# A change to a kernel

A Trainium2 kernel in raw Bass. Each change is traced through the code before it is run; then its result is given, and at the end why.

## The inputs

From the reference program:

~~~python
kernel_name = 'mk_gnn_ffn_d2_gnn_r32_20dd61'
~~~

The reference program's inputs, by name, type and shape:

~~~text
x: float32 [3125, 256]
src: int32 [53125]
dst: int32 [53125]
edge_attr_4: float32 [53125, 4]
edge_attr_8: float32 [53125, 8]
node_vec1: float32 [3125, 1]
L0_gnn_eps: float32 [1]
L0_gnn_W1: float32 [256, 512]
L0_gnn_b1: float32 [512]
L0_gnn_W2: float32 [512, 256]
L0_gnn_b2: float32 [256]
L0_gnn_gamma: float32 [256]
L0_gnn_beta: float32 [256]
L0_ffn_gate_w: float32 [256, 16]
L0_ffn_gate_b: float32 [16]
L0_ffn_w1: float32 [16, 256, 512]
L0_ffn_b1: float32 [16, 512]
L0_ffn_w2: float32 [16, 512, 256]
L0_ffn_b2: float32 [16, 256]
L0_ffn_gamma: float32 [256]
L0_ffn_beta: float32 [256]
L1_gnn_sc_w0: float32 [64, 64]
L1_gnn_sc_w1: float32 [64, 64]
L1_gnn_lin1_w0: float32 [64, 64]
L1_gnn_lin1_w1: float32 [64, 64]
L1_gnn_fc_w1: float32 [8, 64]
L1_gnn_fc_w2: float32 [64, 256]
L1_gnn_lin2_w00: float32 [64, 64]
L1_gnn_lin2_w01: float32 [64, 64]
L1_gnn_lin2_w10: float32 [64, 64]
L1_gnn_lin2_w11: float32 [64, 64]
L1_ffn_W1: float32 [256, 1024]
L1_ffn_b1: float32 [1024]
L1_ffn_Wg: float32 [1024, 8]
L1_ffn_bg: float32 [8]
L1_ffn_Wd: float32 [8, 1024, 256]
L1_ffn_bd: float32 [8, 256]
~~~

## The kernel

This version passes the check below. Parts that the changes do not touch are left out, as marked.

~~~python
from contextlib import ExitStack
import math
import concourse.bass as bass
from concourse import mybir
N, D = 3125, 256
E = 53125
P = 125
T = N // P
G = 5
NG = T // G
W = G * P
CUTS = [(0, 313), (313, W)]
# ... lines 13 to 21 left out
KC = 2
SB = KC * 128
NB = -(-E // SB)
NPAIR = NB + T - 1
# ... lines 26 to 65 left out
def load_inputs(nc, k):
    with Phase(nc, "load") as ph:
# ... lines 68 to 101 left out
        def _(pool):
# ... lines 103 to 107 left out
            pool.iota(iota_i[:, :], pattern=[[1, N]], base=0, channel_multiplier=0).then_inc(made, 1)
# ... lines 109 to 121 left out
        def _(dve):
# ... lines 123 to 126 left out
            dve.tensor_copy(k.iota[:, :], iota_i[:, :]).then_inc(copied, 1)
# ... lines 128 to 204 left out
def sort_edges(nc, k):
    with ExitStack() as held:
# ... lines 207 to 210 left out
        e.onehot = sb("onehot", [128, ER, T, EG], BF16)
# ... lines 212 to 217 left out
def count_edges(nc, k, e):
    BG = T * EG
    chunks = [(c, min(128, BG - c)) for c in range(0, BG, 128)]
    with Phase(nc, "count") as ph:
# ... lines 222 to 270 left out
        def _(dve):
# ... lines 272 to 283 left out
            for r in range(ER):
                dve.tensor_tensor(e.onehot[0:P, r, :, :], view[:, r, :].unsqueeze(1).to_broadcast([P, T, EG]),
                                  k.iota[0:P, 0:T].unsqueeze(2).to_broadcast([P, T, EG]), ALU.is_equal).then_inc(step, 1)
# ... lines 287 to 291 left out
            for r in range(ER):
                chain(dve.tensor_tensor(e.cum[0:P, r + 1, :], e.cum[0:P, r, :],
                                        e.onehot[0:P, r, :, :].rearrange("p t g -> p (t g)"), ALU.add))
# ... lines 295 to 298 left out
            for c, (at, n) in enumerate(chunks):
                chain(dve.tensor_copy(totals[0:n, c:c + 1], ps_tot[0:n, c:c + 1]))
                dve.tensor_copy(totals_b[0:n, c, :], totals[0:n, c:c + 1].to_broadcast([n, 128])).then_inc(totb_ready, 1)
# ... lines 302 to 308 left out
def place_edges(nc, k, e):
    BG = T * EG
    with Phase(nc, "place") as ph:
# ... lines 312 to 340 left out
        def _(pe):
            for c in range(NC):
                last = pe.matmul(ps_number[:, c:c + 1], k.iota[0:1, c * 128:(c + 1) * 128], k.onesf[0:1, 0:1], start=True, stop=True)
            last.then_inc(number_ready, 1)
            unsorted = pe.value_load(e.unsorted[0:1, 0:1], min_val=0, max_val=E)
            with pe.If(unsorted != 0):
                for r in range(ER):
# ... lines 348 to 350 left out
                    pe.matmul(ps_rank[r % 2][0:P, :], k.tri[0:P, 0:P], e.onehot[0:P, r, :, :].rearrange("p t g -> p (t g)"),
# ... lines 352 to 375 left out
        def _(dve):
            unsorted = dve.value_load(e.unsorted[0:1, 0:1], min_val=0, max_val=E)
            with dve.If(unsorted != 0):
                for r in range(ER):
                    dve.wait_ge(rank_ready, r + 1)
                    s = sel[0:P, r % 2, :]
                    dve.tensor_tensor(s, ps_rank[r % 2][0:P, :], e.onehot[0:P, r, :, :].rearrange("p t g -> p (t g)"), ALU.mult)\
# ... lines 383 to 424 left out
            chain(dve.tensor_tensor(cmp[:, :, :], number[:, :].unsqueeze(2).to_broadcast([128, NC, T]),
                                    end.unsqueeze(1).to_broadcast([128, NC, T]), ALU.is_ge))
            chain(dve.tensor_reduce(blk_f[:, :], cmp[:, :, :], AX.X, ALU.add))
            chain(dve.tensor_tensor(cmp[:, :, :], cmp[:, :, :], dshift[:, :].unsqueeze(1).to_broadcast([128, NC, T]), ALU.mult))
# ... lines 429 to 437 left out
def node_ids(k, tile):
    return k.iota[:, ds(tile * P, P)].unsqueeze(1).to_broadcast([128, 2, P])
def pair_edges(nc, k):
    with Phase(nc, "pair") as ph:
        recs_t = [ph.sb(f"recs_t{h}", [128, 128, KC, REC]) for h in range(2)]
        at_b, before_b = ph.sb("at_b", [128, T + 1]), ph.sb("before_b", [128, T + 1])
        pairs_n, some = ph.sb("pairs_n", [128, T]), ph.sb("some", [128, T])
        pair_end, shift, dshift = ph.sb("pair_end", [128, 2, T]), ph.sb("shift", [128, T]), ph.sb("dshift", [128, T])
        cmp, col = ph.sb("cmp", [128, 2, T]), ph.sb("col", [128, 2, 2])
        wide = ph.sb("wide", [128, 2, 2, 128])
        tile_row, block_row = ph.sb("tile_row", [128, 256]), ph.sb("block_row", [128, 256])
        chosen = ph.sb("chosen", [128, 2, NPAIR])
        ps_row = ph.ps("row", [128, 2, 256])
        ps_field = [ph.ps(f"field{f}", [128, KC, NPAIR]) for f in range(2)]
        recs_in = ph.sems("recs_in", 2)
        step, wide_made, rows_ready, chosen_made, field_ready = (
            ph.sem(x) for x in ("step", "wide_made", "rows_ready", "chosen_made", "field_ready"))
        block = ph.ctx.enter_context(nc.Block())
        @block.sync
        def _(sp):
            for h, (at, n) in enumerate(HALVES):
                sp.dma_start(recs_t[h][0:n, :, :, :].rearrange("b p u w -> b (p u w)"),
                             k.recs[at * SB:(at + n) * SB, :].rearrange("(b r) w -> b (r w)", r=SB)).then_inc(recs_in[h], 16)
        @block.tensor
        def _(pe):
            pe.wait_ge(wide_made, 4)
            for q in range(2):
                for c in range(2):
                    last = pe.matmul(ps_row[:, q, c * 128:(c + 1) * 128], wide[:, q, c, :], k.ident[:, :], start=True, stop=True)
            last.then_inc(rows_ready, 1)
            pe.wait_ge(chosen_made, 2)
            for h in range(2):
                pe.wait_ge(recs_in[h], 16)
            for f, w in enumerate((SRC_F, DST)):
                for u in range(KC):
                    for h, (at, n) in enumerate(HALVES):
                        last = pe.matmul(ps_field[f][:, u, :], recs_t[h][0:n, :, u, w], chosen[0:n, h, :], start=(h == 0), stop=(h == 1))
                last.then_inc(field_ready, 1)
        @block.vector
        def _(dve):
            done = [0]
            def chain(ins):
                done[0] += 1
                ins.then_inc(step, 1)
                dve.wait_ge(step, done[0])
            def whole(out, x, size, off):
                chain(dve.tensor_scalar(out, x, 1.0 / size, (off + 0.5) / size - 0.5, ALU.mult, ALU.add))
                chain(dve.tensor_scalar(out, out, MAGIC, None, ALU.add))
                chain(dve.tensor_scalar(out, out, MAGIC, None, ALU.subtract))
            start = k.tile_start
            whole(at_b[:, :], start[:, :], SB, 0.0)
            whole(before_b[:, :], start[:, :], SB, -1.0)
            chain(dve.tensor_tensor(some[:, :], start[:, 1:T + 1], start[:, 0:T], ALU.is_gt))
            chain(dve.tensor_tensor(pairs_n[:, :], before_b[:, 1:T + 1], at_b[:, 0:T], ALU.subtract))
            chain(dve.scalar_tensor_tensor(pairs_n[:, :], pairs_n[:, :], 1.0, some[:, :], ALU.add, ALU.mult))
            chain(dve.tensor_copy(pair_end[:, 0, :], pairs_n[:, :]))
            side, gap = 0, 1
            while gap < T:
                chain(dve.tensor_copy(pair_end[:, 1 - side, 0:gap], pair_end[:, side, 0:gap]))
                chain(dve.tensor_tensor(pair_end[:, 1 - side, gap:T], pair_end[:, side, gap:T], pair_end[:, side, 0:T - gap], ALU.add))
                side, gap = 1 - side, 2 * gap
            end = pair_end[:, side, :]
            chain(dve.tensor_tensor(shift[:, :], pairs_n[:, :], end, ALU.subtract))
            chain(dve.tensor_tensor(shift[:, :], shift[:, :], at_b[:, 0:T], ALU.add))
            chain(dve.memset(dshift[:, :], 0.0))
            chain(dve.tensor_tensor(dshift[:, 0:T - 1], shift[:, 1:T], shift[:, 0:T - 1], ALU.subtract))
            lanes = k.lane[:, :].unsqueeze(2).to_broadcast([128, 2, T])
            chain(dve.tensor_tensor(cmp[:, :, :], lanes, end.unsqueeze(1).to_broadcast([128, 2, T]), ALU.is_ge))
            chain(dve.tensor_reduce(col[:, 0, :], cmp[:, :, :], AX.X, ALU.add))
            chain(dve.tensor_tensor(cmp[:, :, :], cmp[:, :, :], dshift[:, :].unsqueeze(1).to_broadcast([128, 2, T]), ALU.mult))
            chain(dve.tensor_reduce(col[:, 1, :], cmp[:, :, :], AX.X, ALU.add))
            chain(dve.tensor_tensor(col[:, 1, :], col[:, 1, :], k.lane[:, :], ALU.add))
            for q in range(2):
                for c in range(2):
                    dve.tensor_copy(wide[:, q, c, :], col[:, q, c:c + 1].to_broadcast([128, 128])).then_inc(wide_made, 1)
            dve.wait_ge(rows_ready, 1)
            chain(dve.tensor_copy(block_row[:, :], ps_row[:, 1, :]))
            for h in range(2):
                dve.tensor_scalar(chosen[:, h, :], block_row[:, 0:NPAIR], k.lane[:, h:h + 1], None, ALU.is_equal).then_inc(chosen_made, 1)
            chain(dve.tensor_copy(tile_row[:, :], ps_row[:, 0, :]))
            chain(dve.tensor_scalar(k.pair_tile[0:1, :], tile_row[0:1, 0:NPAIR], float(T - 1), None, ALU.min))
            dve.wait_ge(field_ready, 1)
            dve.tensor_copy(k.pair_src[:, :, :].rearrange("p n u -> p u n"), ps_field[0][:, :, :])
            dve.wait_ge(field_ready, 2)
            dve.scalar_tensor_tensor(k.pair_dst[:, :, :].rearrange("p n u -> p u n"),
# ... lines 523 to 529 stand in the diff
        ps_sum = [ph.ps(f"sum{b}", [128, D]) for b in range(ZB)]
        got_in = ph.sems("got_in", RING)
        summed, added, masked = ph.sem("summed"), ph.sem("added"), ph.sem("masked")
        block = ph.ctx.enter_context(nc.Block())
        @block.gpsimd
        def _(pool):
            for n in range(NPAIR):
                if n >= RING:
                    pool.wait_ge(summed, n - RING + 1)
                for u in range(KC):
                    pool.indirect_dma_start(
                        got[:, n % RING, u, :], None, k.xn_dram,
                        bass.IndirectOffsetOnAxis(ap=k.pair_src[:, n, u:u + 1].bitcast(U32), axis=0)).then_inc(got_in[n % RING], 16)
        @block.tensor
        def _(pe):
            for n in range(NPAIR):
                pe.wait_ge(masked, n + 1)
                pe.wait_ge(got_in[n % RING], (n // RING + 1) * 16 * KC)
                for u in range(KC):
                    last = pe.matmul(ps_sum[n % ZB][0:P, :], onehot[n % OB][:, u, :], got[:, n % RING, u, :],
                                     start=(u == 0), stop=(u == KC - 1))
                last.then_inc(summed, 1)
# ... lines 552 to 570 stand in the diff
    with Phase(nc, "gin") as ph:
        w1, w2 = ph.sb("w1", [128, 2, HID]), ph.sb("w2", [128, HC, D])
        h = ph.sb("h", [128, G, D])
        h_t = ph.sb("h_t", [128, 2, W])
        hid = ph.sb("hid", [128, HC, W])
        h2 = ph.sb("h2", [128, 2, NG, W])
        stats = ph.sb("stats", [128, 2, 2 * NG, 6])
        mv, std, rstd = ph.sb("mv", [128, 2, 2]), ph.sb("std", [128, 2]), ph.sb("rstd", [128, 2])
        scale, shift = ph.sb("scale", [128, 2]), ph.sb("shift", [128, 2])
        bn = ph.sb("bn", [128, G, 2, P])
        ps_t = [ph.ps(f"t{s}", [128, 2, 128]) for s in range(2)]
        ps_h = [ph.ps(f"h{s}", [128, 512]) for s in range(4)]
        ps_o = [ph.ps(f"o{s}", [128, 512]) for s in range(2)]
        back = ps_h
        w_in = ph.sem("w_in")
        h_made, turned, kept = ph.sem("h_made"), ph.sem("turned"), ph.sem("kept")
        hid_sum, hid_made, out_sum, out_made = ph.sem("hid_sum"), ph.sem("hid_made"), ph.sem("out_sum"), ph.sem("out_made")
        step, bn_std, bn_ready = ph.sem("step"), ph.sem("bn_std"), ph.sem("bn_ready")
        bn_made, bn_turned, x_made, gate = ph.sem("bn_made"), ph.sem("bn_turned"), ph.sem("x_made"), ph.sem("gate")
        block = ph.ctx.enter_context(nc.Block())
        @block.sync
        def _(sp):
            sp.dma_start(w1[:, :, :], k.L0_gnn_W1.rearrange("(c p) h -> p c h", p=128)).then_inc(w_in, 16)
            sp.dma_start(w2[:, :, :], k.L0_gnn_W2.rearrange("(c p) h -> p c h", p=128)).then_inc(w_in, 16)
        @block.vector
        def _(dve):
            def start_rows(i, first=False):
                for j in range(G):
                    if not first:
                        dve.wait_ge(turned, i * G + j - G + 1)
                        pass_on(dve, gate)
                    dve.scalar_tensor_tensor(h[0:P, j, :], row(k.xn_sb, i * G + j), k.eps[0:P, 0:1], row(k.agg, i * G + j, 0, D),
                                             ALU.mult, ALU.add).then_inc(h_made, 1)
            def statistics(i):
                for c, (a, b) in enumerate(CUTS):
                    for m in range(2):
                        dve.wait_ge(out_made, i * 4 + 2 * c + m + 1)
                        pass_on(dve, gate)
                        dve.bn_stats(stats[:, m, ds(i * 2 + c, 1), :].rearrange("p o w -> p (o w)"),
                                     h2[:, m, ds(i, 1), a:b].rearrange("p o w -> p (o w)")).then_inc(step, 1)
            start_rows(0, first=True)
            with dve.Fori(1, NG) as i:
                start_rows(i)
                statistics(i - 1)
            statistics(NG - 1)
            done = [4 * NG]
            def chain(ins):
                done[0] += 1
                ins.then_inc(step, 1)
                dve.wait_ge(step, done[0])
            dve.wait_ge(step, done[0])
            for m in range(2):
                chain(dve.bn_aggr(mv[:, m, :], stats[:, m, :, :].rearrange("p n w -> p (n w)")))
            dve.wait_ge(bn_std, 1)
            chain(dve.reciprocal(rstd[:, :], std[:, :]))
            chain(dve.tensor_tensor(scale[:, :], rstd[:, :], k.cols[:, GNN_GAMMA:GNN_GAMMA + 2], ALU.mult))
            chain(dve.tensor_tensor(shift[:, :], mv[:, :, 0], scale[:, :], ALU.mult))
            dve.tensor_tensor(shift[:, :], k.cols[:, GNN_BETA:GNN_BETA + 2], shift[:, :], ALU.subtract).then_inc(bn_ready, 1)
            with dve.Fori(0, NG) as i:
                for j in range(G):
                    dve.wait_ge(bn_turned, i * G + j + 1)
                    pass_on(dve, gate)
                    dve.tensor_tensor(row(k.x_sb, i * G + j), back[j % 4][0:P, 0:D], row(k.x_sb, i * G + j), ALU.add).then_inc(x_made, 1)
        @block.scalar
        def _(act):
            def keep_turned(i):
                for j in range(G):
                    act.wait_ge(turned, i * G + j + 1)
                    act.activation(h_t[:, :, j * P:(j + 1) * P], ps_t[j % 2][:, :, 0:P], ACT.Copy).then_inc(kept, 1)
            def keep_hidden(i):
                for c, (a, b) in enumerate(CUTS):
                    for m in range(HC):
                        act.wait_ge(hid_sum, i * 2 * HC + c * HC + m + 1)
                        act.activation(hid[:, m, a:b], ps_h[m][:, 0:b - a], ACT.Relu,
                                       bias=k.cols[:, GNN_B1 + m:GNN_B1 + m + 1]).then_inc(hid_made, 1)
            def keep_out(i):
                for c, (a, b) in enumerate(CUTS):
                    for m in range(2):
                        act.wait_ge(out_sum, i * 4 + 2 * c + m + 1)
                        pass_on(act, gate)
# ... lines 651 to 731 left out
class Experts:
    def __init__(self, nc, ctx, name, n, picks, hid, own_w1):
# ... lines 734 to 738 left out
        self.onehot = sb("onehot", [128, n, self.cols], BF16)
# ... lines 740 to 745 left out
def pick_slots(nc, k, m, bias_dram):
# ... lines 747 to 750 left out
    with Phase(nc, f"{m.name}_slots") as ph:
# ... lines 752 to 775 left out
        flat = m.onehot[:, :, :].rearrange("p e c -> p (e c)")
        @block.tensor
        def _(pe):
            pe.matmul(ps_lane[:, :], k.iota[0:1, 0:128], k.onesf[0:1, 0:1], start=True, stop=True).then_inc(lane_made, 1)
# ... lines 780 to 802 left out
        def _(dve):
# ... lines 804 to 812 left out
            for q in range(m.picks):
                chain(dve.tensor_scalar(planes[:, q, :], k.iota[0:P, 0:T], float(P), float(q * N + 1), ALU.mult, ALU.add))
            chain(dve.tensor_scalar(number[0:P, :], number[0:P, :], lane_col[0:P, :], None, ALU.add))
            dve.wait_ge(tot_ready, 1)
            for c, (at, w) in enumerate(chunks):
                chain(dve.tensor_copy(totals[0:w, c:c + 1], ps_tot[0:w, c:c + 1]))
                dve.tensor_copy(totals_b[0:w, c, :], totals[0:w, c:c + 1].to_broadcast([w, 128])).then_inc(totb_ready, 1)
# ... lines 820 to 838 left out
            chain(dve.tensor_tensor(base[:, :, :], base[:, :, :], pad[:, :].unsqueeze(2).to_broadcast([128, n, cols]), ALU.add))
# ... lines 840 to 848 left out
            dve.tensor_tensor(by_home[0:P, :, :], k.iota[0:P, 0:m.blocks].unsqueeze(1).to_broadcast([P, cols, m.blocks]),
                              home[0:P, :].unsqueeze(2).to_broadcast([P, cols, m.blocks]), ALU.is_equal).then_inc(by_home_made, 1)
            for c in range(cols):
                if c >= TB:
                    dve.wait_ge(placed, c - TB + 1)
                dve.tensor_scalar(by_lane[c % TB][0:P, :], k.iota[0:P, 0:TOK], lane[0:P, c:c + 1], number[0:P, c:c + 1],
                                  ALU.is_equal, ALU.mult).then_inc(by_lane_made, 1)
            chain(dve.tensor_tensor(cmp[:, :, :], k.iota[:, 0:m.blocks].unsqueeze(2).to_broadcast([128, m.blocks, n]),
                                    end.unsqueeze(1).to_broadcast([128, m.blocks, n]), ALU.is_ge))
# ... lines 858 to 862 left out
            chain(dve.tensor_scalar(empty[:, :], token_f[:, :], 0.0, None, ALU.is_equal))
# ... lines 864 to 866 left out
            chain(dve.tensor_scalar(spare[:, :], k.iota[:, 0:m.blocks], float(TOK), float(m.picks * N + 1), ALU.mult, ALU.add))
# ... lines 868 to 870 left out
def run_experts(nc, k, m, w1_dram, w2_dram, bias_row, function, beta=None):
    HC = m.hid // 128
    S = 4
    with Phase(nc, f"{m.name}_run") as ph:
# ... lines 875 to 975 left out
        def _(dve):
            if beta is not None:
                dve.tensor_tensor(k.x_sb[0:P, :, :], k.x_sb[0:P, :, :], beta[0:P, :].unsqueeze(1).to_broadcast([P, T, D]), ALU.add)
# ... lines 979 to 1016 left out
def best_of(dve, chain, logit, best, score, place, onehot, n, iota_down):
    wide = [P, T, n]
    chain(dve.tensor_reduce(best, logit, AX.X, ALU.max))
    chain(dve.tensor_tensor(score, logit, best.unsqueeze(2).to_broadcast(wide), ALU.is_equal))
    chain(dve.tensor_tensor(score, score, iota_down.unsqueeze(1).to_broadcast(wide), ALU.mult))
    chain(dve.tensor_reduce(place, score, AX.X, ALU.max))
    chain(dve.tensor_tensor(onehot, iota_down.unsqueeze(1).to_broadcast(wide), place.unsqueeze(2).to_broadcast(wide), ALU.is_equal))
def make_iota_down(dve, chain, k, down, n):
    chain(dve.tensor_scalar(down, k.iota[0:P, 0:n], -1.0, float(n), ALU.mult, ALU.add))
# ... lines 1026 to 1031 left out
def route_first(nc, k, m):
    with Phase(nc, "route0") as ph:
# ... lines 1034 to 1051 left out
        def _(dve):
# ... lines 1053 to 1063 left out
            def logits(i):
                dve.wait_ge(logit_sum, i * G + G)
                dve.tensor_tensor(logit[0:P, ds(i * G, G), :], ps_l[0:P, :, :],
                                  k.gate_b[0:P, :].unsqueeze(1).to_broadcast([P, G, m.n]), ALU.add).then_inc(logit_made, 1)
# ... lines 1068 to 1080 left out
            picks = m.onehot[0:P, :, :].rearrange("p e (t q) -> p q t e", q=2)
# ... lines 1082 to 1138 left out
def combine_first(nc, k, m):
    K = m.picks
    with Phase(nc, f"{m.name}_combine") as ph:
# ... lines 1142 to 1157 left out
        def _(dve):
            def finish(i):
                group = k.x_sb[0:P, i * G:i * G + G, :]
                dve.wait_ge(zn_made, i * G + G)
                dve.tensor_tensor(zn[0:P, :, :], zn[0:P, :, :], k.gamma[0:P, :].unsqueeze(1).to_broadcast([P, G, D]), ALU.mult)\
# ... lines 1163 to 1228 left out
def edge_table(nc, k):
    with Phase(nc, "table") as ph:
# ... lines 1231 to 1239 left out
        apart, turned, kept, made, y_made, added = (ph.sem(x) for x in ("apart", "turned", "kept", "made", "y_made", "added"))
# ... lines 1241 to 1260 left out
        def _(dve):
# ... lines 1262 to 1272 left out
            def add_self(i):
                for j in range(G):
# ... lines 1275 to 1277 left out
                    dve.scalar_tensor_tensor(x[:, 0:MUL], ps_s[j % 2][0:P, 0:MUL], a, x[:, 0:MUL], ALU.mult, ALU.add).then_inc(added, 1)
                    dve.scalar_tensor_tensor(vectors_apart(x), ps_s[j % 2][0:P, MUL:D].rearrange("p (c u) -> p c u", c=3), a,
                                             vectors_apart(x), ALU.mult, ALU.add).then_inc(added, 1)
# ... lines 1281 to 1328 left out
        def _(pe):
# ... lines 1330 to 1340 left out
            def products(i, first=False):
                for j in range(G):
                    pe.wait_ge(kept, i * G + j + 1)
                    if j >= 1 and (not first or j >= 2):
                        pe.wait_ge(y_made, i * G + j - 1)
                        pe.wait_ge(added, (i * G + j - 1) * 2)
                    elif not first:
                        pe.wait_ge(y_made, i * G)
                        pe.wait_ge(added, i * G * 2)
# ... lines 1350 to 1359 left out
def sum_messages(nc, k):
    with Phase(nc, "msg") as ph:
# ... lines 1362 to 1364 left out
        onehot = [ph.sb(f"onehot{b}", [128, 2, P]) for b in range(2)]
# ... lines 1366 to 1378 left out
        ea0_made, part_made, masked, msg_step, msg_made, summed, added = (
            ph.sem(x) for x in ("ea0_made", "part_made", "masked", "msg_step", "msg_made", "summed", "added"))
# ... lines 1381 to 1412 left out
        def _(pe):
# ... lines 1414 to 1420 left out
            def add_up(n, b):
                pe.wait_ge(ea0_made, 2 * n + 2)
                pe.wait_ge(msg_made, n + 1)
                for h, mask in enumerate((onehot_ea0[b], onehot[b])):
# ... lines 1425 to 1429 left out
            def turn(i, first=False):
                for s in range(SLOTS):
# ... lines 1432 to 1443 left out
                    if not first or s >= 2:
                        if not first or s >= 4:
                            pe.wait_ge(added, n - 3)
# ... lines 1447 to 1452 left out
            pe.wait_ge(added, NEB - 3)
            add_up(NEB - 2, 0)
            pe.wait_ge(added, NEB - 2)
            add_up(NEB - 1, 1)
        @block.scalar
        def _(act):
# ... lines 1459 to 1468 left out
            def scale_onehots(n, s, b):
                act.wait_ge(masked, n + 1)
                pass_on(act, gate)
                for u in range(2):
                    act.activation(onehot_ea0[b][:, u, :], onehot[b][:, u, :], ACT.Copy, scale=rec[s % SLOTS][:, u, 8:9])\
# ... lines 1474 to 1493 left out
        def _(dve):
# ... lines 1495 to 1502 left out
            def add_sum(n, b, tile, any_before=True):
                dve.wait_ge(summed, n + 1)
                if any_before:
                    dve.wait_ge(added, n)
                dve.tensor_tensor(row(k.agg, tile), ps_z[b][0:P, :, :].rearrange("p h v -> p (h v)"), row(k.agg, tile), ALU.add)\
                   .then_inc(added, 1)
            def turn(i, first=False):
                tile_before = None if first else tile_of(i * SLOTS - 1)
                for s in range(SLOTS):
# ... lines 1512 to 1516 left out
                    dve.tensor_tensor(onehot[b][:, :, :], node_ids(k, tile), rec[s][:, :, DST:DST + 1].to_broadcast([128, 2, P]),
                                      ALU.is_equal).then_inc(masked, 1)
                    w, y, m = ps_w[b], got[s], msg[b]
                    ea1 = rec[s][:, :, 9:12].unsqueeze(3).to_broadcast([128, 2, 3, MUL])
                    dve.wait_ge(got_in[s], i * 32 + 32)
                    dve.wait_ge(w_sum, n + 1)
                    dve.tensor_tensor(m[:, :, 0:9:8, :], w[:, :, 0:2, :], y[:, :, 0:1, :].to_broadcast([128, 2, 2, MUL]), ALU.mult)\
# ... lines 1524 to 1528 left out
                    dve.tensor_tensor(m[:, :, 1:4, :], w[:, :, 3:4, :].to_broadcast([128, 2, 3, MUL]), y[:, :, 1:4, :], ALU.mult)
                    dve.wait_ge(msg_step, n * 2 + 2)
                    dve.tensor_tensor(m[:, :, 5:8, :], m[:, :, 8:9, :].to_broadcast([128, 2, 3, MUL]), ea1, ALU.mult)
                    dve.tensor_tensor(m[:, :, 4, :], w[:, :, 2, :], dot[b][:, :, :], ALU.mult).then_inc(msg_made, 1)
                    if not first or s >= 1:
                        add_sum(n - 1, 1 - b, tile_before, any_before=not first or s >= 2)
# ... lines 1535 to 1538 left out
            add_sum(NEB - 1, 1, tile_of(NEB - 1))
def update_nodes(nc, k):
    FACTOR = C_X / math.sqrt(20.0) / math.sqrt(2 * MUL)
    with Phase(nc, "update") as ph:
# ... lines 1543 to 1547 left out
        raw_zero, raw_in, w_made, staged, turned, kept, made, added, gate = (
            ph.sem(x) for x in ("raw_zero", "raw_in", "w_made", "staged", "turned", "kept", "made", "added", "gate"))
# ... lines 1550 to 1558 left out
        def _(dve):
# ... lines 1560 to 1567 left out
            def add(i, j):
# ... lines 1569 to 1571 left out
                dve.scalar_tensor_tensor(x[:, 0:MUL], ps_o[j % 4][0:P, 0:MUL], a, x[:, 0:MUL], ALU.mult, ALU.add).then_inc(added, 1)
                dve.scalar_tensor_tensor(vectors_apart(x), ps_o[j % 4][0:P, MUL:D].rearrange("p (c u) -> p c u", c=3), a,
                                         vectors_apart(x), ALU.mult, ALU.add).then_inc(added, 1)
# ... lines 1575 to 1598 left out
        def _(pe):
# ... lines 1600 to 1609 left out
            def products(i, j, first=False):
                pe.wait_ge(kept, i * G + j + 1)
                if j == 4:
                    pe.wait_ge(added, i * G * 2 + 2)
                elif not first:
                    pe.wait_ge(added, i * G * 2)
# ... lines 1616 to 1631 left out
def route_second(nc, k, m):
    HC = m.hid // 128
    with Phase(nc, "route1") as ph:
# ... lines 1635 to 1657 left out
        def _(dve):
# ... lines 1659 to 1685 left out
            chain(dve.tensor_tensor(logit[0:P, :, :], ps_l[0][0:P, 0:T * m.n].rearrange("p (t e) -> p t e", e=m.n),
                                    k.bg[0:P, :].unsqueeze(1).to_broadcast([P, T, m.n]), ALU.add))
            make_iota_down(dve, chain, k, down[0:P, :], m.n)
            best_of(dve, chain, logit[0:P, :, :], best[0:P, :], score[0:P, :, :], place[0:P, :], picked[0:P, :, :], m.n, down[0:P, :])
            dve.tensor_tensor(shifted[0:P, :, :], logit[0:P, :, :], best[0:P, :].unsqueeze(2).to_broadcast([P, T, m.n]), ALU.subtract)\
               .then_inc(shift_made, 1)
            chain(dve.tensor_copy(m.onehot[0:P, :, :].rearrange("p e t -> p t e"), picked[0:P, :, :]))
# ... lines 1693 to 1766 left out
def build(nc, inputs, out, stop=99):
# ... lines 1768 to 1775 left out
    with ExitStack() as ctx:
# ... lines 1777 to 1785 left out
        k.iota = sb("iota", [128, N])
# ... lines 1787 to 1796 left out
        k.pair_tile = sb("pair_tile", [1, NPAIR], I32)
        k.pair_dst = sb("pair_dst", [128, NPAIR, KC])
        k.pair_src = sb("pair_src", [128, NPAIR, KC], I32)
# ... lines 1800 to 1810 left out
        with nc.sbuf_tensor("agg0", [128, T, D], F32) as k.agg:
# ... lines 1812 to 1851 left out
~~~

## The check

Each version is built for the chip and then run in the instruction-level simulator with its race detector on. The run must end, and the outputs must be finite and agree with the reference within bounds. A version can fail by a data race, a semaphore race, a deadlock, NaN or inf, wrong values, a read of memory that it has not written, or a refusal by the build. The simulator fills memory that was never written with NaN and refuses most reads of bytes that still belong to an earlier tile. The race detector takes semaphore waits and drains, with what follows from them, as order. Queue order serves between TensorE's matmuls and transposes, except in the row-tile case below; on another engine it does not order a compute instruction's write after an earlier compute instruction's read, whatever the distance. It also counts as data races, when nothing orders them, two engines on one PSUM bank and 32-partition quadrant, reads included; two matmuls from different row tiles of one tiling mode into one bank and quadrant; and two Pool instructions in which different Q7 cores both read or both write the same 16 partitions, the cores being counted from each operand's start partition. A wait on an engine's compute instruction covers its earlier compute instructions. Most reads of SBUF or PSUM bytes last written under another tensor's name are refused, padding included.

## Change 1, to the kernel above

~~~diff
--- before.py
+++ after.py
@@ -523,7 +523,8 @@
                                      tile_row[:, 0:NPAIR].unsqueeze(1).to_broadcast([128, KC, NPAIR]), float(-P),
                                      ps_field[1][:, :, :], ALU.mult, ALU.add)
 def sum_neighbours(nc, k):
-    RING, OB, ZB = 12, 4, 4
+    RING, AHEAD = 20, 6
+    OB = ZB = AHEAD + 1
     with Phase(nc, "sum") as ph:
         got = ph.sb("got", [128, RING, KC, D])
         onehot = [ph.sb(f"onehot{b}", [128, KC, P]) for b in range(OB)]
@@ -552,19 +553,19 @@
         @block.vector
         def _(dve):
             dve.memset(k.agg[:, :, 0:D], 0.0).then_inc(added, 1)
+            dve.wait_ge(added, 1)
             def add_sum(n):
                 tile = dve.value_load(k.pair_tile[0:1, n:n + 1], min_val=0, max_val=T - 1)
                 dve.wait_ge(summed, n + 1)
                 dve.tensor_tensor(row(k.agg, tile, 0, D), ps_sum[n % ZB][0:P, :], row(k.agg, tile, 0, D), ALU.add).then_inc(added, 1)
-            for n in range(NPAIR):
-                if n >= 1:
-                    dve.wait_ge(added, n)
-                dve.tensor_tensor(onehot[n % OB][:, :, :], k.iota[:, 0:P].unsqueeze(1).to_broadcast([128, KC, P]),
-                                  k.pair_dst[:, n, :].unsqueeze(2).to_broadcast([128, KC, P]), ALU.is_equal).then_inc(masked, 1)
-                if n >= 1:
-                    add_sum(n - 1)
-            dve.wait_ge(added, NPAIR)
-            add_sum(NPAIR - 1)
+            for n in range(NPAIR + AHEAD):
+                if n > AHEAD:
+                    dve.wait_ge(added, n - AHEAD + 1)
+                if n < NPAIR:
+                    dve.tensor_tensor(onehot[n % OB][:, :, :], k.iota[:, 0:P].unsqueeze(1).to_broadcast([128, KC, P]),
+                                      k.pair_dst[:, n, :].unsqueeze(2).to_broadcast([128, KC, P]), ALU.is_equal).then_inc(masked, 1)
+                if n >= AHEAD:
+                    add_sum(n - AHEAD)
 def gin_mlp(nc, k):
     HID = 512
     HC = HID // 128
~~~

### Trace

1. The diff, in its order.
   - `RING` 12 to 20: `got` is [128, 20, 2, 256] and `got_in` has 20 semaphores.
   - `AHEAD` = 6 and `OB = ZB = 7`: seven `onehot` buffers and seven `ps_sum` tiles.
   - A new `dve.wait_ge(added, 1)` after the memset of `k.agg`.
   - The vector loop runs `NPAIR + AHEAD` trips. The wait on `added` becomes `n - AHEAD + 1` for n > 6, the mask write is guarded by `n < NPAIR`, and `add_sum(n - AHEAD)` runs from n = 6. The tail pair after the loop is removed.

2. Constants. NB = ceil(53125 / 256) = 208 (207 × 256 = 52992, 208 × 256 = 53248), T = 25, so NPAIR = 232. The loop runs n = 0..237. Masks are made for 0..231, and `add_sum` gets 0 (n = 6) through 231 (n = 237). Every pair is added exactly once.

3. SBUF space. `got` costs 20 × 2 × 256 × 4 = 40960 bytes per partition and the masks 7 × 1000 = 7000, about 47960 together. Does that fit? The `gin` phase reads the same `k.agg`, `k.xn_sb` and `k.x_sb`. Its printed tensors are `w1` 4096, `w2` 8192 (HC × D × 4 = 4 × 256 × 4 = 4096, see step 4), `h` 5120, `h_t` 5000, `hid` 10000, `h2` 25000 and `bn` 5000.

4. Correction to step 3: `w2` is 4096 bytes, not 8192. The printed sum is 4096 + 4096 + 5120 + 5000 + 10000 + 25000 + 5000 = 58312 bytes plus `stats` and small columns. The sum phase stays more than 10000 bytes below it. Most of the allocations around the two calls in `build` are left out, but `gin` needs the tensors that carry the data, so nothing printed makes the sum phase the tighter one.

5. PSUM space and banks. Each `ps_sum` is 256 fp32, half a bank. Do two tiles share a bank? In the version before, mask n follows `added` >= n, while `add_sum(n - 1)` comes after mask n. Matmul n therefore has no order against the read of `ps_sum[(n-1) % 4]`. That version passes a detector that counts two engines on one bank and quadrant, so neighbouring tiles lie in different banks. Seven such tiles take 7 of the 8 banks the Trainium skill gives in its PSUM page. The `gin` phase has eight PSUM tensors (2 + 4 + 2), which fills exactly 8 under the same layout, so no bank is held from outside. This closes with one bank to spare.

6. Semaphores. The phase goes from 15 to 23. The `gin` phase declares `w_in`, three, four, three and four, that is 15. The overview page of the Trainium skill gives 256 per core. How many are held elsewhere is left out, but eight more are few.

7. First trips of the vector queue. The memset makes `added` 1, and `wait_ge(added, 1)` waits for it. Trips 0 to 5 write only masks 0..5, into distinct buffers. Trip 6 has no wait (6 > 6 is false), writes `onehot[6]`, then runs `add_sum(0)`. Does `add_sum(0)` read `k.agg` before the memset lands? The upfront wait closes it.
   Trip 7 waits `added` >= 2. The memset gives 1 and `add_sum(m)` brings it to m + 2, so 2 means `add_sum(0)` has completed.

8. Mask reuse. Trip 7 writes `onehot[0]`, which matmul 0 reads. Is that read over? `add_sum(0)` ran `dve.wait_ge(summed, 1)`, and `summed` 1 comes from the last matmul of pair 0, which covers u = 0 too. In general trip n waits `added` >= n - 5, which is `add_sum(n - 7)`, and that waited `summed` >= n - 6, which is matmul n - 7. Since n - 7 has the slot of n, the seven buffers are exactly enough. Middle trip n = 100: wait 95, `add_sum(93)` complete, matmul 93 done, and 100 % 7 = 93 % 7 = 2.

9. PSUM reuse. Matmul 7 overwrites `ps_sum[0]`, which `add_sum(0)` reads. The tensor queue waits `masked` >= 8, and that increment comes from the mask of trip 7, issued after `added` >= 2. For n = 100, `masked` >= 101 follows completion of `add_sum(93)`. Meanwhile the tensor engine may be at any of pairs m + 1..m + 6 while the vector engine reads m. Modulo 7 these never equal m, so they are other tiles, and by step 5 must be other banks. Step 5 showed this directly for neighbours only. Could tiles two apart, such as 0 and 2, share one? With equal 1 KiB tiles packed in order, neighbours 0 and 1 or 1 and 2 would already share; a layout that separates all neighbours in sequence is one bank each.

10. The accumulator row. Two successive pairs may name the same `tile`, so `add_sum(m)` reads what `add_sum(m - 1)` wrote. Is there a wait between? The Trainium skill's VectorE page warns that the drain does not make such a read safe. Trip n runs `add_sum(n - 6)` after `added` >= n - 5, which is completion of `add_sum(n - 7)`. That is exactly the predecessor, and it holds through the tail: trip 232 waits 227 (`add_sum(225)`) then adds 226; trip 237 waits 232 (`add_sum(230)`) then adds 231. The additions keep their order, so rounding is unchanged.

11. Counts on `masked`. Increments 1..7 are issued by one engine with no wait between. Can the wait for `masked` >= 1 be met by a later mask? The VectorE queue is strict FIFO by the TensorE page, and under the check a wait on an engine's compute instruction covers its earlier compute instructions. It closes.

12. The gather ring. Pool at n >= 20 waits `summed` >= n - 19, which is matmul n - 20, the last reader of the slot. Trip 20 waits 1. Both DMAs of a pair raise `got_in[n % 20]` by 16, and PE waits (n // 20 + 1) × 32, the full total, so a partial count cannot pass. The next pair on that semaphore is issued only after PE has passed the wait. At n = 231, slot 11, the value is 12 × 32 = 384, below the earlier largest of 20 × 32 = 640. Each gather writes all 128 partitions and D columns of its slot, so new slots are written before reading.

13. Deadlock. The first blocking wait on the vector side is `summed` >= 1 at trip 6. PE needs `masked` >= 1 (trip 0) and `got_in[0]` >= 32, which Pool issues with no wait. Later, `add_sum(m)` needs matmul m, whose mask was made six trips before or on the same trip; Pool issues m once matmul m - 20 is done. No cycle. In the tail all masks exist.
   Up to 40 gathers may be queued against 24; the hangs page names too many descriptors for the carveout as a cause of hanging but gives no count that 40 plain row gathers would exceed.

14. `value_load` still comes just before its `tensor_tensor`, 232 times as before, from `k.pair_tile` written in the earlier phase. Operand shapes and dtypes are unchanged.

15. Weighing. No fault is found. The riskiest new access is matmul n writing `ps_sum[n % 7]` against the read in `add_sum(n - 7)`, closed by `dve.wait_ge(added, n - AHEAD + 1)` before the mask. Residual risk lies in seven PSUM banks and the deeper gather queue. The forecast is a pass.

Verdict before the run: it passes the check (chance of passing: 93 in 100).

### Result

The version passed the check. It also gave the right result on a Trainium2 chip.

## Why change 1 passed

A near version failed with a data race:

~~~text
RaceCondition: Single-core race (core 0)
READ(agg0) without proper synchronization with prior op WRITE(agg0) which is DVE instruction #232, but this READ is only synchronized with DVE instructions through #226.
Prior Instruction I-3725 : DVE TensorTensor out=[dt.float32@agg0_set:R[DVE_tmp_3730][[6400, 125], [1, 256]]] in=[dt.float32@sum_ps_sum0_set:[[256, 125], [1, 256]], dt.float32@agg0_set:R[DVE_tmp_3730][[6400, 125], [1, 256]]] op=AluOpType.add  update:S[sum_added]++1
[cut]
~~~

From that version to this one:

~~~diff
--- before.py
+++ after.py
@@ -561,5 +561,5 @@
             for n in range(NPAIR + AHEAD):
                 if n > AHEAD:
-                    dve.wait_ge(added, n - AHEAD)
+                    dve.wait_ge(added, n - AHEAD + 1)
                 if n < NPAIR:
                     dve.tensor_tensor(onehot[n % OB][:, :, :], k.iota[:, 0:P].unsqueeze(1).to_broadcast([128, KC, P]),
~~~

The row of `k.agg` could break most easily. Two successive pairs may name one `tile`, so `add_sum(m)` can read what `add_sum(m - 1)` has just written on the same engine. Off TensorE the check takes only waits and drains as order, and the Trainium skill's VectorE page says the pipeline DRAIN does not make a same-engine read-after-write safe.

The memset raises `added` to 1 and `add_sum(m)` raises it to m + 2. At trip n, `dve.wait_ge(added, n - AHEAD + 1)` asks for n - 5, which is completion of `add_sum(n - 7)`. `add_sum(n - 6)` follows it, so its predecessor is always done.

The near version waited for n - 6, which covers only `add_sum(n - 8)`. Its message says just that: a READ of `agg0` not ordered after the WRITE by DVE instruction #232, synchronized only through #226. The prior instruction reads `sum_ps_sum0`, so its pair is a multiple of 7; the reader is likely the next pair's `tensor_tensor`, which the message does not print.

The same line frees `ps_sum[n % ZB]`: matmul n needs `masked` at n + 1, raised after `add_sum(n - 7)` completed. With ZB = 7 that is exactly the last reader of the tile.

The trace in hindsight. The forecast was right. Step 10 decided it, naming `add_sum(n - 7)` as exactly the predecessor; steps 8 and 9 close the mask and PSUM reuse with the same wait. Step 13 is false twice. "six trips before or on the same trip": mask m is made at trip m and `add_sum(m)` runs at trip m + 6, so always six before. "The first blocking wait on the vector side is `summed` >= 1": `dve.wait_ge(added, 1)` comes first and is met by the memset. Steps 3, 4 and 6 rested on left-out allocations; the build settles the space and semaphore doubts. The chip run gave the right result with the deeper gather queue that step 13 left open.

To carry over. When an accumulation is delayed behind a lookahead loop, recount the semaphore from its first increment, memset included, and check that the wait before each add covers the immediately preceding add to a possibly equal row.
